# A change to a kernel

A Trainium2 kernel in raw Bass. Each change is traced through the code before it is run; then its result is given, and at the end why.

## The inputs

From the reference program:

~~~python
kernel_name = 'mk_cond_resid_d2_seqx_r4_6ac99e'
_drawn_inputs = setup_inputs
def setup_inputs(seed: int=0):
    np.random.seed(seed)
    _w = jnp.asarray
    def _rec_inputs():
        import jax
        import jax.numpy as jnp
        _rk = jax.random.key(seed)
        x = -0.000125 + 0.9999 * jax.random.normal(jax.random.fold_in(_rk, 1), (16, 256, 256), jnp.float32)
        _lenS = 256 - jax.random.randint(jax.random.fold_in(_rk, 7), (16,), 0, max(1, 256 // 4) + 1, jnp.int32)
        _lenS2 = 256 - jax.random.randint(jax.random.fold_in(_rk, 8), (16,), 0, max(1, 256 // 4) + 1, jnp.int32)
        cond_1024 = jax.random.uniform(jax.random.fold_in(_rk, 11), (16, 256), jnp.float32, 0.0, 0.999927)
        return (x, cond_1024)
    x, cond_1024 = _rec_inputs()
    def _L0_cond_setup():
        import jax, jax.numpy as jnp
        import numpy as np
        DT = 0.001
        key = jax.random.key(seed)
        k1, k2 = jax.random.split(key)
        inputs = jax.random.normal(k1, (16, 512, 256), dtype=jnp.float32)
        initial_state = jax.random.uniform(k2, (16, 256), dtype=jnp.float32)
        return {'inputs': inputs, 'initial_state': initial_state}
    _L0_cond_all = _L0_cond_setup()
    _L0_cond_in = {k: v for k, v in _L0_cond_all.items() if k in ()}
    del _L0_cond_all
    def _L1_cond_setup():
        import jax, jax.numpy as jnp
        import numpy as np
        D, HS, HE, E, K = (256, 512, 256, 8, 2)
        B, T = (4, 256)
        N_SHARED = 1
        key = jax.random.key(seed)
        ks = jax.random.split(key, 9)
        g = lambda k, shape, s: jax.random.normal(k, shape, jnp.float32) * s
        return {'x': g(ks[0], (B, T, D), 1.0), 't_emb': g(ks[1], (B, D), 1.0), 'router_W': g(ks[2], (2 * D, E), 0.01), 'router_bias': jnp.zeros((E,), jnp.float32), 'w1': g(ks[3], (D, HS), 0.02), 'w3': g(ks[4], (D, HS), 0.02), 'w2': g(ks[5], (HS, D), 0.02), 'W1e': g(ks[6], (E, D, HE), 0.02), 'W2e': g(ks[7], (E, HE, D), 0.02)}
    _L1_cond_all = _L1_cond_setup()
    _L1_cond_in = {k: v for k, v in _L1_cond_all.items() if k in ('router_W', 'router_bias', 'w1', 'w3', 'w2', 'W1e', 'W2e')}
    del _L1_cond_all
    return {'x': x, 'cond_1024': cond_1024, 'L1_cond_router_W': _L1_cond_in['router_W'], 'L1_cond_router_bias': _L1_cond_in['router_bias'], 'L1_cond_w1': _L1_cond_in['w1'], 'L1_cond_w3': _L1_cond_in['w3'], 'L1_cond_w2': _L1_cond_in['w2'], 'L1_cond_W1e': _L1_cond_in['W1e'], 'L1_cond_W2e': _L1_cond_in['W2e']}
def setup_inputs(seed=0):
    import zlib
    import numpy as np
    out = dict(_drawn_inputs(seed))
    spreads = {'L1_cond_router_bias': (0.0, 0.646)}
    factors = {'L1_cond_router_W': 5.024, 'L1_cond_W1e': 4.891, 'L1_cond_W2e': 4.037}
    for name, (base, spread) in spreads.items():
        noise = np.random.default_rng([zlib.crc32(name.encode()), seed]).standard_normal(out[name].shape)
        drawn = base * np.exp(spread * noise) if base else spread * noise
        out[name] = jnp.asarray(drawn.astype(out[name].dtype))
    for name, factor in factors.items():
        out[name] = (out[name] * factor).astype(out[name].dtype)
    return out
~~~

## The kernel

This version passes the check below. Parts that the changes do not touch are left out, as marked.

~~~python
import concourse.bass as bass
from concourse import mybir
from contextlib import ExitStack
P = 128
T = 256
GT = 512
CHUNK = 1024
STAGE_END = (8, 24, 40, 72)
def build_spiking_moe(nc, x_t, cond_t, router_w, router_b, w_all, out, x_slots, y_rows):
    F32 = mybir.dt.float32
    F32R = mybir.dt.float32r
    I32 = mybir.dt.int32
    ALU = mybir.AluOpType
    ACT = mybir.ActivationFunctionType
    AX = mybir.AxisListType
    CC, _, N = x_t.shape
    C = CC * P
    NB = cond_t.shape[2]
    E = router_b.shape[0]
    NG = N // GT
    NS = NG // 2
    BG = GT // T
    TT = GT // P
    NT = N // P
    ROUTES = NG // 2
    RT = NT // ROUTES
    RB = NB // ROUTES
    SB = 4
    UP_S, EXP = 0, 2 * CHUNK
    SHARED_CHUNKS = EXP // CHUNK
    NCHUNK = SHARED_CHUNKS + E
    SPACE = N + P
    DUMMY = E * SPACE
    STEPS = STAGE_END[-1] // 2
    STAGES = len(STAGE_END)
    PADS = 15
# ... lines 37 to 42 stand in the diff
    W = BG * (T + 1)
    LONGEST = max(b - a for a, b in zip((0,) + STAGE_END, STAGE_END))
# ... lines 45 to 51 left out
    with ctx:
        def sb(name, shape, dt=F32):
            return ctx.enter_context(nc.sbuf_tensor(name, shape, dt))
        def sem(name):
            return ctx.enter_context(nc.semaphore(name))
# ... lines 57 to 65 stand in the diff
        x_hi = sb("x_hi", [P, CC, GT], F32R)
        x_lo = sb("x_lo", [P, CC, GT], F32R)
        parts = sb("parts", [P, 8, GT], F32R)
        works = sb("works", [P, 2 + SB, GT])
# ... lines 70 to 76 left out
        earlier = sb("earlier", [P, P])
        count = sb("count", [P, P])
        count_p = sb("count_p", [P, P])
        first_e = sb("first_e", [P, E + 1])
# ... lines 81 to 86 stand in the diff
        sel_2 = sb("sel_2", [P, RT, E])
        equal = sb("equal", [P, RT, E])
        weight = sb("weight", [P, RT, E])
        best = sb("best", [P, RT])
        first = sb("first", [P, RT])
        hot = sb("hot", [P, 2, NT, E])
        member = [sb(f"member{n}", [P, E, RT + 1]) for n in range(2)]
        prefix = sb("prefix", [P, E, RT + 1])
        slot_e = sb("slot_e", [P, E, RT])
# ... lines 96 to 107 stand in the diff
        done_t = sb("done_t", [P, E + 1])
        starts = sb("starts", [P, E + 1])
        ahead_t = sb("ahead_t", [P, E + 1])
        row_e = sb("row_e", [P, E + 1])
        row_d = sb("row_d", [P, E])
        taken = sb("taken", [P, E])
        past = sb("past", [P, LONGEST, E])
        past_d = sb("past_d", [P, LONGEST, E])
        past_n = sb("past_n", [P, LONGEST])
# ... lines 117 to 119 left out
        pad_i = sb("pad_i", [P, E], I32)
        chosen = sb("chosen", [P, 2, NT])
# ... lines 122 to 127 left out
        gate_m = sb("gate_m", [P, 2, NT])
        gate = sb("gate", [P, 2, NT])
        xt_hi = [parts[:, n, :].rearrange("p (c s) -> p c s", c=CC) for n in (0, 1)]
        xt_lo = [parts[:, n, :].rearrange("p (c s) -> p c s", c=CC) for n in (2, 3)]
# ... lines 132 to 138 stand in the diff
        all_sums = front[:, 1, :, :].rearrange("p c w -> p (c w)")
        all_floors = front[:, 2, :, :].rearrange("p c w -> p (c w)").bitcast(I32)
        all_spikes = front[:, 1, :, :].rearrange("p c (b t) -> p (c b) t", b=BG)[:, :, 0:T]
# ... lines 142 to 152 stand in the diff
        ps_x, ps_h = [ps[0], ps_d[0]], [ps[2], ps_d[1]]
        ps_r = ctx.enter_context(nc.psum_tensor("ps_r", [P, GT], F32))
        ps_t = ctx.enter_context(nc.psum_tensor("ps_t", [P, GT], F32))
        s_w = [sem(f"w_loaded{n}") for n in range(NCHUNK)]
# ... lines 157 to 160 left out
        s_const = sem("const_made")
# ... lines 162 to 171 left out
        s_x1 = sem("x1_made")
# ... lines 173 to 179 left out
        s_xev = sem("x1_rows_copied")
        s_route = sem("route_step")
        s_prefix = sem("prefixes_made")
        s_ranks = sem("ranks_summed")
        s_taken = sem("ranks_taken")
# ... lines 185 to 191 stand in the diff
        s_up = sem("up_done")
# ... lines 193 to 195 left out
        s_down = sem("down_done")
        s_base = sem("base_made")
        s_xg = [sem(f"tiles_loaded{n}") for n in range(XR)]
        s_ext = sem("exp_x_transposed")
# ... lines 200 to 204 left out
        s_ehhi = sem("exp_h_hi_made")
# ... lines 206 to 217 stand in the diff
        def rows_at(g):
            return TT * (g % NS)
        def home_of(g):
            return TT * (NS + g) if g < NS else TT * (g - NS)
        def stage_of(s):
            return sum(2 * s >= end for end in STAGE_END)
# ... lines 224 to 227 left out
        def _(sp):
            def load_x(g, c):
                n = g % 4
                if g >= 4:
                    sp.wait_ge(s_xhi, g - 3)
                    sp.wait_ge(s_xlo, g - 3)
                    sp.wait_ge(s_logit, g - 3)
# ... lines 235 to 241 stand in the diff
                    row_i[0:1, 2 * s:2 * s + 4], engines=[mybir.EngineType.SP], min_val=0,
                    max_val=DUMMY + (E - 1) * P)
                for n in range(4):
                    row_of[2 * s + n] = loaded[n]
                    row_of.pop(2 * s + n - 6, None)
            def clear_pads(a):
# ... lines 248 to 281 stand in the diff
            for k in range(SHARED_CHUNKS):
                load_w(k)
            sp.dma_start(w_down[:, :], w_all[:, NCHUNK * CHUNK:(NCHUNK + 1) * CHUNK]).then_inc(s_wdown, 16)
            sp.dma_start(rw[:, :, :], router_w).then_inc(s_small, 16)
            sp.dma_start(rb[:, :], router_b.partition_broadcast(P)).then_inc(s_small, 16)
            for g in range(1, 4):
# ... lines 288 to 316 stand in the diff
                nc.gpsimd.dma_start(w_lo[:, cols], w_all[:, cols], accum_op=ALU.add).then_inc(s_wlo[k], 16)
            def shared_step(g, n):
                if n in (0, 1, 2, 4):
                    pool.wait_ge(s_up, g * SB + (1, 2, 3, None, 4)[n])
                else:
                    pool.wait_ge(s_down, g * SB + (None, None, None, 1, None, 2, 3, 4)[n])
# ... lines 323 to 327 left out
            def scatter(r, first=0, end=RT):
                pool.wait_ge(s_slot, r + 1)
                for t in range(first, end):
                    g = (r * RT + t) // TT
                    if r < 2:
                        shared_step(1 + r + (t + 4) // 8, (t + 4) % 8)
                    else:
                        expert_step((3 if r == 2 else 10) + t // 2, t % 2 == 1)
                    pool.wait_ge(s_xev, 2 * g + 1 + t % TT // 2)
                    for k in range(2):
# ... lines 338 to 356 stand in the diff
            pool.wait_ge(s_const, 1)
            nc.gpsimd.memset(by_batch(mask[:, :])[:, :, 0:1], 0.0).then_inc(s_const, 1)
            nc.gpsimd.memset(ident[:, :], 0.0).then_inc(s_const, 1)
# ... lines 360 to 369 stand in the diff
                           allow_small_or_imprecise_dtypes=True).then_inc(s_const, 1)
            nc.gpsimd.iota(first_e[:, :], pattern=[[SPACE, E + 1]], base=0, channel_multiplier=0,
# ... lines 372 to 378 stand in the diff
                                    base=0, pattern=[[1, P]], channel_multiplier=-1).then_inc(s_const, 1)
            nc.gpsimd.memset(same_e[:, :, 0:1], 0.0).then_inc(s_const, 1)
            for k in range(SHARED_CHUNKS):
# ... lines 382 to 394 left out
            scatter(1, 0, 4)
# ... lines 396 to 412 stand in the diff
                act_e.wait_ge(s_x[g % 4][c], 16 * (g // 4 + 1))
                after(act_e, s_scan[c], g)
# ... lines 415 to 417 left out
            def round_up(g, c):
                act_e.wait_ge(s_cond, 16)
                act_e.wait_ge(s_scan[c], g + 1)
                after(act_e, s_spike, g)
                for b in range(BG):
                    nc.scalar.activation(by_batch(floors[c])[:, b, :], by_batch(sums[c])[:, b, :], ACT.Identity,
# ... lines 424 to 430 stand in the diff
            def split(g):
                act_e.wait_ge(s_x1, g + 1)
                after(act_e, s_up, g * SB)
                after(act_e, s_xlo, g)
                nc.scalar.activation(x_hi[:, :, :], x1k[g % 4][:, :, :], ACT.Copy).then_inc(s_xhi, 1)
            def split_first():
                act_e.wait_ge(s_x1, 1)
                for c in range(CC):
                    nc.scalar.activation(x_hi[:, c, :], x1k[0][:, c, :], ACT.Copy).then_inc(
                        s_xhi if c == CC - 1 else s_part, 1)
            def copy_rows(g, r):
                act_e.wait_ge(s_xt, 2 * g + r + 1)
# ... lines 443 to 450 stand in the diff
            def silu(g, b):
                act_e.wait_ge(s_up, g * SB + b + 1)
                after(act_e, s_hid, g * SB + b - 1)
                nc.scalar.activation(act[:, b % 2, :], ps[2 * (b % 2)][:, :], ACT.Silu).then_inc(s_act, 1)
            def cond_kept():
                act_e.wait_ge(s_cl, 1)
                nc.scalar.activation(cond_logit[:, :, :].rearrange("p b e -> p (b e)"), ps_r[:, PS_COND:GT],
                                     ACT.Copy).then_inc(s_clc, 1)
# ... lines 459 to 559 left out
            def experts():
                for s in range(STEPS + 3):
                    if s < STEPS:
                        act_e.wait_ge(s_ext, s + 1)
                        after(act_e, s_eup, s - 1)
                        nc.scalar.activation(xt_hi[s % 2].rearrange("p c s -> p (c s)"), ps_x[s % 2][:, :],
                                             ACT.Copy).then_inc(s_exhi, 1)
                    if 1 <= s <= STEPS:
                        act_e.wait_ge(s_eup, s)
                        after(act_e, s_eht, s - 2)
                        nc.scalar.activation(gelu[:, (s - 1) % 2, :], ps[1][:, :], ACT.Gelu).then_inc(s_ege, 1)
                    if 2 <= s <= STEPS + 1:
                        act_e.wait_ge(s_eht, s - 1)
                        after(act_e, s_edn, s - 3)
                        nc.scalar.activation(ht_hi[s % 2].rearrange("p c s -> p (c s)"), ps_h[s % 2][:, :],
# ... lines 575 to 582 stand in the diff
            make_rates(0, 0)
# ... lines 584 to 596 left out
            act_e.wait_ge(s_down, NS * SB)
            experts()
            act_e.wait_ge(s_eht, STEPS)
# ... lines 600 to 602 left out
        def _(dve):
            route_n = [0]
            gate_n = [0]
            def step_done(ins):
                route_n[0] += 1
                ins.then_inc(s_route, 1)
            def step_before():
                dve.wait_ge(s_route, route_n[0])
# ... lines 611 to 624 left out
            def spike(g):
                dve.wait_ge(s_floor, g + 1)
                rows = front[:, 2, :, :].rearrange("p c (b t) -> p (c b) t", b=BG).bitcast(I32)
# ... lines 628 to 678 left out
            def choose(r):
                tiles = slice(r * RT, (r + 1) * RT)
                dve.wait_ge(s_score, r + 1)
                step_done(nc.vector.tensor_tensor(sel[:, :, :], score[:, tiles, :],
                                                  rb[:, :].unsqueeze(1).to_broadcast([P, RT, E]), ALU.add))
# ... lines 684 to 689 stand in the diff
                yield from one_hot(r, 1, sel_2)
                step_before()
                step_done(nc.vector.tensor_tensor(member[r % 2][:, :, 1:RT + 1],
# ... lines 693 to 697 left out
                nc.vector.tensor_tensor_scan(prefix[:, :, :].rearrange("p e t -> p (e t)"),
                                             same_e[:, :, :].rearrange("p e t -> p (e t)"),
                                             member[r % 2][:, :, :].rearrange("p e t -> p (e t)"), 0.0,
                                             ALU.mult, ALU.add).then_inc(s_prefix, 1)
                yield 0.25
            def place(r):
                tiles = slice(r * RT, (r + 1) * RT)
# ... lines 705 to 729 left out
            def tile_list(n):
# ... lines 731 to 763 left out
                step_before()
                step_done(nc.vector.tensor_reduce(past_r[:, 0:m], past_d[:, 0:m, :], axis=AX.X, op=ALU.add))
                yield 0.35
# ... lines 767 to 772 stand in the diff
                    yield 0.2
# ... lines 774 to 785 stand in the diff
                    yield 0.2
                    step_before()
                    step_done(nc.vector.scalar_tensor_tensor(taken[:, :], taken[:, :], 0.0, left[:, 1:E + 1],
                                                             ALU.max, ALU.min))
                    yield 0.2
# ... lines 791 to 823 stand in the diff
                    ins.then_inc(s_gate, 1)
# ... lines 825 to 837 stand in the diff
                need_last()
                done(nc.vector.tensor_scalar(denom_e[:, :], denom[:, :], 1e-9, None, ALU.add))
                done(nc.vector.tensor_scalar(big[:, :], denom[:, :], 1e-9, None, ALU.is_gt))
# ... lines 841 to 857 left out
            def split_lo(g):
                dve.wait_ge(s_xhi, g + 1)
                nc.vector.tensor_tensor(x_lo[:, :, :], x1k[g % 4][:, :, :], x_hi[:, :, :].bitcast(F32),
                                        ALU.subtract).then_inc(s_xlo, 1)
            def split_first():
                for c in range(CC):
# ... lines 864 to 867 left out
                    nc.vector.tensor_tensor(x_lo[:, c, :], x1k[0][:, c, :], x_hi[:, c, :].bitcast(F32),
                                            ALU.subtract).then_inc(s_xlo if c == CC - 1 else s_part, 1)
            def finish(g):
                dve.wait_ge(s_down, (g + 1) * SB)
                dve.wait_ge(s_xev, 2 * (g + 1))
                if g < NS:
# ... lines 874 to 893 stand in the diff
                    last.then_inc(s_cmid if k == 0 else s_comb, 1)
            def stream():
# ... lines 896 to 935 left out
                yield 0.8
# ... lines 937 to 947 stand in the diff
                    (1.3, 1.6, 1.6, 1.6, 1.6, 1.3, 1.3, 1.3, 5.3),
# ... lines 949 to 955 left out
            def shared(g, fill):
# ... lines 957 to 964 stand in the diff
                    if b == SB - 1 and g + 1 < NG and g + 1 != NS:
                        split_lo(g + 1)
                    fill(g, 2 * b + 1)
# ... lines 968 to 994 stand in the diff
                        dve.wait_ge(s_exhi, s + 1)
                        after(dve, s_eup, s - 1)
# ... lines 997 to 1002 stand in the diff
                        dve.wait_ge(s_ehhi, s - 1)
                        after(dve, s_edn, s - 3)
                        nc.vector.tensor_tensor(ht_lo[s % 2].rearrange("p c s -> p (c s)"), ps_h[s % 2][:, :],
                                                ht_hi[s % 2].rearrange("p c s -> p (c s)").bitcast(F32),
                                                ALU.subtract).then_inc(s_ehlo, 1)
# ... lines 1008 to 1010 left out
            dve.wait_ge(s_const, CONSTS)
# ... lines 1012 to 1022 left out
            for c in range(CC):
                nc.vector.tensor_tensor(cond_rw[:, c, :, :], cond[:, c, :].unsqueeze(2).to_broadcast([P, NB, E]),
                                        rw[:, CC + c, :].unsqueeze(1).to_broadcast([P, NB, E]),
                                        ALU.mult).then_inc(s_crw, 1)
# ... lines 1027 to 1036 left out
            for g in range(NS, NG):
                if g > NS:
# ... lines 1039 to 1046 stand in the diff
                nc.tensor.matmul(out, x_hi, w_hi, start=start, stop=False, skip_group_check=True)
                nc.tensor.matmul(out, x_lo, w_hi, start=False, stop=False, skip_group_check=True)
# ... lines 1049 to 1062 left out
            def down(g, b):
                pe.wait_ge(s_hid, g * SB + b + 1)
# ... lines 1065 to 1092 left out
            def ranks(r):
                pe.wait_ge(s_prefix, r + 1)
                after(pe, s_taken, 2 * r)
                dst = ps_r[:, PS_RANK:PS_TOTAL].rearrange("p (e t) -> p e t", e=E)
                nc.tensor.matmul(dst, earlier[:, :], member[r % 2][:, :, 1:RT + 1], start=True, stop=False)
                nc.tensor.matmul(dst, mask[:, 1:P + 1], prefix[:, :, 0:RT], start=False, stop=True)
                nc.tensor.matmul(ps_r[:, PS_TOTAL:PS_TOTAL + E], mask[:, 1:P + 1], prefix[:, :, RT],
                                 start=True, stop=True).then_inc(s_ranks, 1)
# ... lines 1101 to 1156 left out
            def load_experts(s):
                if s == 0 or stage_of(s - 1) < stage_of(s):
                    pe.wait_ge(s_list, stage_of(s) + 1)
                _, loaded = nc.values_load_multi_w_load_instructions(
                    exp_i[0:1, 2 * s:2 * s + 4], engines=[mybir.EngineType.PE],
                    min_val=0, max_val=(E - 1) * CHUNK)
# ... lines 1163 to 1174 left out
            def to_channels(s):
# ... lines 1176 to 1181 left out
                last.then_inc(s_ext, 1)
            def experts_beside(s):
# ... lines 1184 to 1194 left out
                    to_rows(6, 1)
# ... lines 1196 to 1203 stand in the diff
                pe.wait_ge(s_hid, NS * SB)
                for s in range(STEPS + 3):
                    if s % 2 == 0 and s < STEPS:
                        load_experts(s)
                    if s == 1:
                        pe.wait_ge(s_base, 2 * NS)
                    if s < STEPS:
                        to_channels(s)
                    if 1 <= s <= STEPS:
                        pe.wait_ge(s_exlo, s)
                        after(pe, s_ege, s - 1)
                        products(ps[1], xt_hi[(s - 1) % 2], xt_lo[(s - 1) % 2], s - 1, 0).then_inc(s_eup, 1)
# ... lines 1216 to 1243 left out
def kernel(**inputs):
# ... lines 1245 to 1249 left out
    B, seq, C = x.shape
    CC = C // P
    N = B * seq
    w1, w3, w2 = f["L1_cond_w1"], f["L1_cond_w3"], f["L1_cond_w2"]
    w1e, w2e = f["L1_cond_W1e"], f["L1_cond_W2e"]
    E = w1e.shape[0]
# ... lines 1256 to 1274 left out
    F32 = mybir.dt.float32
# ... lines 1276 to 1283 stand in the diff
~~~

## The check

Each version is built for the chip and then run in the instruction-level simulator with its race detector on. The run must end, and the outputs must be finite and agree with the reference within bounds. A version can fail by a data race, a semaphore race, a deadlock, NaN or inf, wrong values, a read of memory that it has not written, or a refusal by the build. The simulator fills memory that was never written with NaN and refuses most reads of bytes that still belong to an earlier tile.

## Change 1, to the kernel above

~~~diff
--- before.py
+++ after.py
@@ -37,6 +37,8 @@
     XR = 4
     UNITS = NT // 2
     YR = 5
+    YB = 10
+    CW = C + 2
     DT = 0.001
     PER_SPIKE = 999.99993896484375
     THIRD = 1.0 / 3.0
@@ -57,9 +59,9 @@
         w_hi = sb("w_hi", [P, NCHUNK * CHUNK], F32R)
         w_lo = sb("w_lo", [P, NCHUNK * CHUNK], F32R)
         w_down = sb("w_down", [P, CHUNK])
-        base = sb("base", [P, NT, C])
+        base = sb("base", [P, NT, CW])
         w_raw_s = base[:, NT - 4 * SHARED_CHUNKS:NT, :].rearrange("p (k t) c -> p k (t c)", k=SHARED_CHUNKS)
-        xg = sb("xg", [P, XR, 2, C])
+        xg = sb("xg", [P, XR, 2, CW])
         w_raw_e = xg[:, :, :, :].rearrange("p (k r) u c -> p k (r u c)", k=2)
         x1k = [sb(f"x1_{n}", [P, CC, GT]) for n in range(4)]
         front = sb("front", [P, 3, CC, W])
@@ -81,6 +83,7 @@
         back_e = sb("back_e", [P, E])
         same_e = sb("same_e", [P, E, RT + 1])
         zeros = sb("zeros", [P, C])
+        nowhere = sb("nowhere", [P, 2 * E, 2])
         logit = sb("logit", [P, RT, E])
         score = sb("score", [P, NT, E])
         sel = sb("sel", [P, RT, E])
@@ -96,12 +99,9 @@
         hot_s = sb("hot_s", [P, 2, RT, E])
         slot_f = sb("slot_f", [P, 2, NT])
         slot_i = sb("slot_i", [P, 2, NT], I32)
-        y_i = sb("y_i", [P, 2, NT], I32)
-        turn = sb("turn", [P, E, STAGES])
-        shift = sb("shift", [P, 1 + E * STAGES])
-        hot_s_flat = hot_s[:, :, :, :].rearrange("p k t e -> p (k t e)")
-        shift_d = hot_s_flat[:, 0:E * STAGES]
-        shift_s = hot_s_flat[:, E * STAGES:E * STAGES + 2 * NT]
+        token = sb("token", [P, NT])
+        tile_e = sb("tile_e", [P, 2 * STEPS])
+        y_row = sb("y_row", [P, 2 * STEPS], I32)
         n_i = sb("n_i", [P, 2, E], I32)
         t_i = sb("t_i", [P, E], I32)
         left = sb("left", [P, E + 1])
@@ -132,7 +132,7 @@
         ht_hi = [parts[:, n, :].rearrange("p (c s) -> p c s", c=CC) for n in (4, 5)]
         ht_lo = [parts[:, n, :].rearrange("p (c s) -> p c s", c=CC) for n in (6, 7)]
         act, hid = works[:, 0:2, :], works[:, 2:2 + SB, :]
-        gelu, y_sb = works[:, 0:2, :], works[:, 2:4, :]
+        gelu = works[:, 0:2, :]
         rates = [front[:, 0, c, :] for c in range(CC)]
         sums = [front[:, 1, c, :] for c in range(CC)]
         floors = [front[:, 2, c, :].bitcast(I32) for c in range(CC)]
@@ -142,11 +142,11 @@
         def by_batch(row):
             return row.rearrange("p (b t) -> p b t", b=BG)
         front_flat = front[:, :, :, :].rearrange("p n c w -> p (n c w)")
-        turned = [front_flat[:, n * NT * E * STAGES:(n + 1) * NT * E * STAGES].rearrange(
-            "p (t s) -> p t s", t=NT) for n in range(2)]
-        first_hid = front_flat[:, 0:2 * GT].rearrange("p (b s) -> p b s", b=2)
-        hot_g = front_flat[:, 0:2 * NT * E].rearrange("p (k t e) -> p k t e", k=2, t=NT)
-        yv = [xg[:, 2 * n:2 * n + 2, :, :].rearrange("p r u c -> p (r u) c") for n in range(2)]
+        more = front_flat[:, 0:6 * GT].rearrange("p (b s) -> p b s", b=6)
+        first_hid = more[:, 4:6, :]
+        y_sb = [works[:, 2 + n, :] for n in range(SB)] + [more[:, n, :] for n in range(YB - SB)]
+        hot_g = [past, past_d]
+        yv = [w_raw_e[:, n, 0:CHUNK].rearrange("p (q c) -> p q c", q=4) for n in range(2)]
         yv += [front_flat[:, n * 4 * C:(n + 1) * 4 * C].rearrange("p (q c) -> p q c", q=4) for n in range(YR - 2)]
         ps = [ctx.enter_context(nc.psum_tensor(f"ps{n}", [P, GT], F32)) for n in range(4)]
         ps_d = [ctx.enter_context(nc.psum_tensor(f"ps_d{n}", [P, GT], F32)) for n in range(2)]
@@ -185,7 +185,7 @@
         s_slot = sem("slots_made")
         s_list = sem("tile_list_made")
         s_gate = sem("gate_step")
-        s_yidx = sem("y_index_step")
+        s_yrow = sem("y_rows_found")
         s_scat = [sem(f"x1_rows_scattered{n}") for n in range(ROUTES)]
         s_dummy = sem("dummy_rows_cleared")
         s_pad = sem("pad_rows_cleared")
@@ -206,12 +206,13 @@
         s_ehlo = sem("exp_h_lo_made")
         s_edn = sem("exp_down_done")
         s_ey = sem("exp_y_copied")
-        s_yst = [sem(f"y_stored{n}") for n in range(2)]
-        s_yv = [sem(f"y_gathered{n}") for n in range(YR)]
+        s_yst = [sem(f"y_scattered{n}") for n in range(YB)]
+        s_yv = [sem(f"y_loaded{n}") for n in range(YR)]
         s_cmid = sem("first_choice_added")
         s_comb = sem("unit_summed")
         s_out = sem("out_stored")
-        CONSTS, GATE_STEPS, Y_STEPS = 19, 11, 8
+        UNIT_AT = (0, 1, 2, 3, 4, 5, 6, 7, 8, 9, 10, 11, 14, 15, 12, 13)
+        CONSTS, GATE_STEPS = 21, 12
         def after(engine, semaphore, value):
             if value > 0:
                 engine.wait_ge(semaphore, value)
@@ -235,7 +236,7 @@
                     sp.wait_ge(s_xt, 2 * (g - 3))
                 sp.dma_start(x1k[n][:, c, :], x_t[c, :, bass.ds(g * GT, GT)]).then_inc(s_x[n][c], 16)
             def load_w(k):
-                sp.dma_start(w_raw_s[:, k, :], w_all[:, k * CHUNK:(k + 1) * CHUNK]).then_inc(s_w[k], 16)
+                sp.dma_start(w_raw_s[:, k, 0:CHUNK], w_all[:, k * CHUNK:(k + 1) * CHUNK]).then_inc(s_w[k], 16)
             row_of = {}
             def load_rows(s):
                 _, loaded = nc.values_load_multi_w_load_instructions(
@@ -248,34 +249,43 @@
                 sp.wait_ge(s_list, STAGES)
                 sp.wait_ge(s_const, CONSTS)
                 _, loaded = nc.values_load_multi_w_load_instructions(
-                    pad_i[0:1, a:a + 4], engines=[mybir.EngineType.SP], min_val=0, max_val=DUMMY - P)
-                for n in range(4):
-                    sp.dma_start(x_slots[bass.ds(loaded[n], P), :], zeros[:, :]).then_inc(s_pad, 16)
+                    pad_i[0:1, a:a + 2], engines=[mybir.EngineType.SP], min_val=0, max_val=DUMMY - P)
+                for n in range(2):
+                    sp.dma_start(x_slots[bass.ds(loaded[n], P), 0:C], zeros[:, :]).then_inc(s_pad, 16)
+                    sp.dma_start(x_slots[bass.ds(loaded[n], P), C:CW], nowhere[:, a + n, :]).then_inc(s_pad, 16)
             def load_tiles(s):
                 n = stage_of(s)
                 if s == 0 or stage_of(s - 1) < n:
                     sp.wait_ge(s_list, n + 1)
                     sp.wait_ge(s_scat[n], 16 * 2 * RT)
                     if n == STAGES - 1:
-                        sp.wait_ge(s_dummy, 16)
-                        sp.wait_ge(s_pad, 16 * E)
+                        sp.wait_ge(s_dummy, 32)
+                        sp.wait_ge(s_pad, 32 * E)
                 if s < XR:
                     sp.wait_ge(s_wneg, NCHUNK)
                 if s % 2 == 0:
                     load_rows(s)
                 after(sp, s_ext, s - XR + 1)
+                after(sp, s_yrow, 2 * (s - XR + 1))
                 for u in range(2):
                     sp.dma_start(xg[:, s % XR, u, :], x_slots[bass.ds(row_of[2 * s + u], P), :]
                                  ).then_inc(s_xg[s % XR], 16)
-            def store_y(s):
-                sp.wait_ge(s_ey, s + 1)
-                sp.dma_start(y_rows[bass.ds(s * 2 * P, 2 * P), :].rearrange("(u p) c -> p u c", p=P),
-                             y_sb[:, s % 2, :].rearrange("p (u c) -> p u c", u=2)).then_inc(s_yst[s % 2], 16)
-            def store_out(u):
-                sp.wait_ge(s_comb, u + 1)
+            def load_y(n):
+                u = UNIT_AT[n]
+                after(sp, s_comb, n - YR + 1)
+                if n == YR - 1:
+                    sp.wait_ge(s_down, NS * SB + 2)
+                sp.dma_start(yv[n % YR].rearrange("p (t k) c -> p t k c", t=2),
+                             y_rows[bass.ds(u * 4 * P, 4 * P), :].rearrange("(t p k) c -> p t k c", t=2, p=P)
+                             ).then_inc(s_yv[n % YR], 16)
+            def store_out(n):
+                u = UNIT_AT[n]
+                sp.wait_ge(s_comb, n + 1)
+                if u // 2 == NG - 1:
+                    sp.wait_ge(s_base, u + 1)
                 at = home_of(u // 2) + 2 * (u % 2)
                 sp.dma_start(out[bass.ds(u * 2 * P, 2 * P), :].rearrange("(t p) c -> p t c", p=P),
-                             base[:, bass.ds(at, 2), :]).then_inc(s_out, 16)
+                             base[:, bass.ds(at, 2), 0:C]).then_inc(s_out, 16)
             load_x(0, 0)
             sp.dma_start(cond[:, :, :], cond_t).then_inc(s_cond, 16)
             load_x(0, 1)
@@ -288,29 +298,38 @@
                 for c in range(CC):
                     load_x(g, c)
             sp.wait_ge(s_const, CONSTS)
-            sp.dma_start(x_slots[bass.ds(DUMMY, E * P), :].rearrange("(p t) c -> p t c", p=P),
-                         zeros[:, :].unsqueeze(1).to_broadcast([P, E, C])).then_inc(s_dummy, 16)
+            dummy = x_slots[bass.ds(DUMMY, E * P), :].rearrange("(t p) c -> p t c", p=P)
+            sp.dma_start(dummy[:, :, 0:C], zeros[:, :].unsqueeze(1).to_broadcast([P, E, C])).then_inc(s_dummy, 16)
+            sp.dma_start(dummy[:, :, C:CW], nowhere[:, E:2 * E, :]).then_inc(s_dummy, 16)
             for g in range(4, NG):
                 for c in range(CC):
                     load_x(g, c)
             for s in range(3):
                 load_tiles(s)
-            for s in range(STEPS + 3):
-                if s >= 3:
-                    store_y(s - 3)
-                if s + 3 < STEPS:
-                    load_tiles(s + 3)
-                if s in (PADS, PADS + 1):
-                    clear_pads(4 * (s - PADS))
-            for u in range(UNITS):
-                store_out(u)
+            for s in range(3, STEPS):
+                load_tiles(s)
+                if PADS <= s < PADS + E // 2:
+                    clear_pads(2 * (s - PADS))
+            for n in range(YB):
+                sp.wait_ge(s_yst[n], 32 * len(range(n, STEPS, YB)))
+            sp.wait_ge(s_ext, STEPS)
+            sp.wait_ge(s_yrow, 2 * STEPS)
+            for n in range(YR):
+                load_y(n)
+            for n in range(UNITS):
+                if UNIT_AT[n] // 2 < NG - 1:
+                    store_out(n)
+                if n + YR < UNITS:
+                    load_y(n + YR)
+            store_out(UNIT_AT.index(UNITS - 2))
+            store_out(UNIT_AT.index(UNITS - 1))
             sp.wait_ge(s_out, 16 * UNITS)
         @block.gpsimd
         def _(pool):
             def load_w(k):
                 if k >= SHARED_CHUNKS + 2:
                     pool.wait_ge(s_wneg, k - 1)
-                nc.gpsimd.dma_start(w_raw_e[:, k % 2, :], w_all[:, k * CHUNK:(k + 1) * CHUNK]).then_inc(s_w[k], 16)
+                nc.gpsimd.dma_start(w_raw_e[:, k % 2, 0:CHUNK], w_all[:, k * CHUNK:(k + 1) * CHUNK]).then_inc(s_w[k], 16)
             def add_w(k):
                 cols = slice(k * CHUNK, (k + 1) * CHUNK)
                 pool.wait_ge(s_wneg, k + 1)
@@ -338,19 +357,13 @@
                         nc.gpsimd.indirect_dma_start(
                             x_slots, bass.IndirectOffsetOnAxis(ap=slot_i[:, k, r * RT + t:r * RT + t + 1], axis=0),
                             base[:, rows_at(g) + t % TT, :], None).then_inc(s_scat[r], 16)
-            def gather_y(u):
-                par = u % YR
-                after(pool, s_comb, u - YR + 1)
-                if u == 2:
-                    pool.wait_ge(s_down, NS * SB + 2)
-                for t in range(2):
-                    if 2 * u + t >= 4:
-                        shared_step(NS + (2 * u + t - 4) // 8, (2 * u + t - 4) % 8)
-                    for k in range(2):
-                        nc.gpsimd.indirect_dma_start(
-                            yv[par][:, 2 * t + k, :], None, y_rows,
-                            bass.IndirectOffsetOnAxis(ap=y_i[:, k, 2 * u + t:2 * u + t + 1], axis=0)
-                        ).then_inc(s_yv[par], 16)
+            def scatter_y(s):
+                pool.wait_ge(s_ey, s + 1)
+                pool.wait_ge(s_yrow, 2 * (s + 1))
+                for u in range(2):
+                    nc.gpsimd.indirect_dma_start(
+                        y_rows, bass.IndirectOffsetOnAxis(ap=y_row[:, 2 * s + u:2 * s + u + 1], axis=0),
+                        y_sb[s % YB][:, u * C:(u + 1) * C], None).then_inc(s_yst[s % YB], 16)
             nc.gpsimd.memset(mask[:, :], 1.0).then_inc(s_const, 1)
             nc.gpsimd.memset(by_batch(rates[0])[:, :, 0:1], 0.0).then_inc(s_const, 1)
             nc.gpsimd.memset(by_batch(rates[1])[:, :, 0:1], 0.0).then_inc(s_const, 1)
@@ -360,10 +373,12 @@
             nc.gpsimd.memset(earlier[:, :], 1.0).then_inc(s_const, 1)
             nc.gpsimd.memset(same_e[:, :, :], 1.0).then_inc(s_const, 1)
             nc.gpsimd.memset(zeros[:, :], 0.0).then_inc(s_const, 1)
+            nc.gpsimd.memset(nowhere[:, :, :], 0.0).then_inc(s_const, 1)
             nc.gpsimd.memset(member[0][:, :, 0:1], 0.0).then_inc(s_const, 1)
             nc.gpsimd.memset(done_t[:, :], 0.0).then_inc(s_const, 1)
             nc.gpsimd.memset(left[:, :], 0.0).then_inc(s_const, 1)
-            nc.gpsimd.memset(shift[:, 0:1], 0.0).then_inc(s_const, 1)
+            nc.gpsimd.iota(token[:, :], pattern=[[2 * P, NT]], base=0, channel_multiplier=2,
+                           allow_small_or_imprecise_dtypes=True).then_inc(s_const, 1)
             nc.gpsimd.iota(count[:, :], pattern=[[1, P]], base=0, channel_multiplier=0,
                            allow_small_or_imprecise_dtypes=True).then_inc(s_const, 1)
             nc.gpsimd.iota(count_p[:, :], pattern=[[P, P]], base=0, channel_multiplier=0,
@@ -372,7 +387,9 @@
                            allow_small_or_imprecise_dtypes=True).then_inc(s_const, 1)
             nc.gpsimd.iota(back_e[:, :], pattern=[[-1, E]], base=E, channel_multiplier=0,
                            allow_small_or_imprecise_dtypes=True).then_inc(s_const, 1)
-            pool.wait_ge(s_const, 16)
+            pool.wait_ge(s_const, 17)
+            nc.gpsimd.iota(nowhere[:, :, 0], pattern=[[P, 2 * E]], base=2 * N, channel_multiplier=1,
+                           allow_small_or_imprecise_dtypes=True).then_inc(s_const, 1)
             nc.gpsimd.affine_select(out=ident[:, :], in_=ident[:, :], compare_op=ALU.not_equal, fill=1.0,
                                     base=0, pattern=[[-1, P]], channel_multiplier=1).then_inc(s_const, 1)
             nc.gpsimd.affine_select(out=earlier[:, :], in_=earlier[:, :], compare_op=ALU.is_gt, fill=0.0,
@@ -396,17 +413,16 @@
             for k in range(SHARED_CHUNKS + 6, NCHUNK):
                 add_w(k)
             scatter(1, 4, RT)
-            for r in range(2, ROUTES):
-                scatter(r)
+            scatter(2)
+            scatter_y(0)
+            scatter_y(1)
+            scatter(3, 0, 4)
+            scatter_y(2)
+            scatter(3, 4, RT)
+            for s in range(3, STEPS):
+                scatter_y(s)
             for k in range(NCHUNK):
                 pool.wait_ge(s_wlo[k], 16)
-            for n in range(2):
-                pool.wait_ge(s_yst[n], 16 * STEPS // 2)
-            pool.wait_ge(s_ext, STEPS)
-            pool.wait_ge(s_gate, GATE_STEPS)
-            pool.wait_ge(s_yidx, Y_STEPS)
-            for u in range(UNITS):
-                gather_y(u)
         @block.scalar
         def _(act_e):
             def make_rates(g, c):
@@ -424,7 +440,7 @@
                                          bias=cond[:, c, BG * g + b:BG * g + b + 1]).then_inc(s_int[c], 1)
             def split_w(k):
                 act_e.wait_ge(s_w[k], 16)
-                raw = w_raw_s[:, k, :] if k < SHARED_CHUNKS else w_raw_e[:, k % 2, :]
+                raw = w_raw_s[:, k, 0:CHUNK] if k < SHARED_CHUNKS else w_raw_e[:, k % 2, 0:CHUNK]
                 cols = slice(k * CHUNK, (k + 1) * CHUNK)
                 nc.scalar.activation(w_hi[:, cols], raw, ACT.Copy)
                 nc.scalar.activation(w_lo[:, cols], raw, ACT.Copy, scale=-1.0).then_inc(s_wneg, 1)
@@ -443,8 +459,8 @@
                 if g >= NS:
                     act_e.wait_ge(s_scat[(g - NS) // 2], 16 * 2 * RT)
                     act_e.wait_ge(s_base, 2 * (g - NS + 1))
-                nc.scalar.activation(base[:, bass.ds(rows_at(g) + 2 * r, 2), :].rearrange("p t c -> p (t c)"),
-                                     ps_t[:, :], ACT.Copy).then_inc(s_xev, 1)
+                nc.scalar.activation(base[:, bass.ds(rows_at(g) + 2 * r, 2), 0:C],
+                                     ps_t[:, :].rearrange("p (t c) -> p t c", t=2), ACT.Copy).then_inc(s_xev, 1)
             def scores(r):
                 act_e.wait_ge(s_lsum, r + 1)
                 nc.scalar.activation(score[:, r * RT:(r + 1) * RT, :], logit[:, :, :], ACT.Sigmoid).then_inc(s_score, 1)
@@ -575,8 +591,10 @@
                                              ACT.Copy).then_inc(s_ehhi, 1)
                     if 3 <= s:
                         act_e.wait_ge(s_edn, s - 2)
-                        after(act_e, s_yst[(s - 3) % 2], 16 * ((s - 3) // 2))
-                        nc.scalar.activation(y_sb[:, (s - 3) % 2, :], ps[3][:, :], ACT.Copy).then_inc(s_ey, 1)
+                        after(act_e, s_yst[(s - 3) % YB], 32 * ((s - 3) // YB))
+                        if s - 3 == SB:
+                            act_e.wait_ge(s_x1, NG)
+                        nc.scalar.activation(y_sb[(s - 3) % YB], ps[3][:, :], ACT.Copy).then_inc(s_ey, 1)
                     if s == STEPS + 2:
                         silu(NS, 0)
                     experts_beside(s)
@@ -684,6 +702,14 @@
                 yield 0.2
                 yield from one_hot(r, 0, sel)
                 step_before()
+                if r >= 2:
+                    dve.wait_ge(s_scat[r - 2], 16 * 2 * RT)
+                rows = slice(rows_at(2 * r), rows_at(2 * r) + RT)
+                step_done(nc.vector.tensor_copy(base[:, rows, C + 1], first[:, :]))
+                yield 0.2
+                step_done(nc.vector.tensor_copy(base[:, rows, C], token[:, tiles]))
+                yield 0.2
+                step_before()
                 step_done(nc.vector.scalar_tensor_tensor(sel_2[:, :, :], hot[:, 0, tiles, :], -1.0e30, sel[:, :, :],
                                                          ALU.mult, ALU.add))
                 yield 0.2
@@ -767,6 +793,8 @@
                 step_done(nc.vector.tensor_scalar(exp_i[:, a:b], past_n[0:1, 0:m], E - 1.0, float(CHUNK),
                                                   ALU.min, ALU.mult))
                 yield 0.2
+                step_done(nc.vector.tensor_scalar(tile_e[:, a:b], past_n[:, 0:m], -1.0, float(E), ALU.mult, ALU.add))
+                yield 0.2
                 if last:
                     step_done(nc.vector.scalar_tensor_tensor(pad_i[:, :], n_i[:, n % 2, :], -(P - 1.0), first_e[:, 0:E],
                                                              ALU.add, ALU.add))
@@ -774,12 +802,6 @@
                 step_before()
                 nc.vector.scalar_tensor_tensor(row_i[:, a:b], past_r[0:1, 0:m], row_e[0:1, 0:1], count_p[0:1, 0:m],
                                                ALU.add, ALU.add).then_inc(s_list, 1)
-                yield 0.2
-                step_done(nc.vector.tensor_scalar(shift[:, 1:].rearrange("p (e n) -> p e n", e=E)[:, :, n], row_e[:, 0:E],
-                                                  -1.0, float(a * P), ALU.mult, ALU.add))
-                yield 0.2
-                step_done(nc.vector.scalar_tensor_tensor(turn[:, :, n], done_t[:, 0:E], float(P), first_e[:, 0:E],
-                                                         ALU.mult, ALU.add))
                 yield 0.2
                 if not last:
                     step_done(nc.vector.tensor_scalar(taken[:, :], starts[:, 0:E], -1.0, float(m), ALU.mult, ALU.add))
@@ -791,33 +813,6 @@
                     step_before()
                     step_done(nc.vector.tensor_tensor(done_t[:, 0:E], done_t[:, 0:E], taken[:, :], ALU.add))
                     yield 0.2
-            def y_index():
-                dve.wait_ge(s_route, route_n[0])
-                dve.wait_ge(s_x1, NG)
-                dve.wait_ge(s_gate, GATE_STEPS)
-                nc.vector.tensor_tensor(shift_d[:, :], shift[:, 1:], shift[:, 0:E * STAGES],
-                                        ALU.subtract).then_inc(s_yidx, 1)
-                yield 0.2
-                for k in range(2):
-                    nc.vector.tensor_tensor(turned[k], slot_f[:, k, :].unsqueeze(2).to_broadcast([P, NT, E * STAGES]),
-                                            turn[:, :, :].rearrange("p e n -> p (e n)").unsqueeze(1)
-                                            .to_broadcast([P, NT, E * STAGES]), ALU.is_ge).then_inc(s_yidx, 1)
-                    yield 1.2
-                for k in range(2):
-                    dve.wait_ge(s_yidx, 2 + k)
-                    nc.vector.tensor_tensor(turned[k], turned[k],
-                                            shift_d[:, :].unsqueeze(1).to_broadcast([P, NT, E * STAGES]),
-                                            ALU.mult).then_inc(s_yidx, 1)
-                    yield 1.2
-                for k in range(2):
-                    dve.wait_ge(s_yidx, 4 + k)
-                    nc.vector.tensor_reduce(shift_s[:, k * NT:(k + 1) * NT], turned[k], axis=AX.X,
-                                            op=ALU.add).then_inc(s_yidx, 1)
-                    yield 1.2
-                dve.wait_ge(s_yidx, Y_STEPS - 1)
-                nc.vector.tensor_tensor(y_i[:, :, :].rearrange("p k t -> p (k t)"), shift_s[:, :],
-                                        slot_f[:, :, :].rearrange("p k t -> p (k t)"), ALU.add).then_inc(s_yidx, 1)
-                yield 0.2
             def gates():
                 def done(ins):
                     gate_n[0] += 1
@@ -825,13 +820,13 @@
                 def need_last():
                     dve.wait_ge(s_gate, gate_n[0])
                 dve.wait_ge(s_route, route_n[0])
-                dve.wait_ge(s_x1, NG)
                 for k in range(2):
-                    done(nc.vector.tensor_tensor(hot_g[:, k, :, :], hot[:, k, :, :], score[:, :, :], ALU.mult))
+                    done(nc.vector.tensor_tensor(hot_g[k][:, :, :], hot[:, k, :, :], score[:, :, :], ALU.mult))
                     yield 0.4
                 need_last()
-                done(nc.vector.tensor_reduce(chosen[:, :, :], hot_g[:, :, :, :], axis=AX.X, op=ALU.add))
-                yield 0.7
+                for k in range(2):
+                    done(nc.vector.tensor_reduce(chosen[:, k, :], hot_g[k][:, :, :], axis=AX.X, op=ALU.add))
+                    yield 0.4
                 need_last()
                 done(nc.vector.tensor_tensor(denom[:, :], chosen[:, 0, :], chosen[:, 1, :], ALU.add))
                 yield 0.2
@@ -874,20 +869,27 @@
                     dve.wait_ge(s_wneg, SHARED_CHUNKS)
                 else:
                     dve.wait_ge(s_scat[g // 2], 16 * 2 * RT)
+                if g == NG - 1:
+                    dve.wait_ge(s_comb, UNIT_AT.index(UNITS - 1) + 1)
                 for d in range(2):
-                    rows = base[:, bass.ds(rows_at(g) + 2 * d, 2), :].rearrange("p t c -> p (t c)")
-                    home = base[:, bass.ds(home_of(g) + 2 * d, 2), :].rearrange("p t c -> p (t c)")
-                    nc.vector.scalar_tensor_tensor(home, ps_d[d][:, :], THIRD, rows,
+                    rows = base[:, bass.ds(rows_at(g) + 2 * d, 2), 0:C]
+                    home = base[:, bass.ds(home_of(g) + 2 * d, 2), 0:C]
+                    nc.vector.scalar_tensor_tensor(home, ps_d[d][:, :].rearrange("p (t c) -> p t c", t=2), THIRD, rows,
                                                    ALU.mult, ALU.add).then_inc(s_base, 1)
-            def unit(u):
-                par, seen, at = u % YR, u // YR + 1, home_of(u // 2) + 2 * (u % 2)
-                dve.wait_ge(s_base, 2 * (u // 2 + 1))
-                dve.wait_ge(s_yv[par], 4 * 16 * seen)
+            def unit(n):
+                u = UNIT_AT[n]
+                par, seen, at = n % YR, n // YR + 1, home_of(u // 2) + 2 * (u % 2)
+                if u // 2 < NG - 1:
+                    dve.wait_ge(s_base, 2 * (u // 2 + 1))
+                else:
+                    dve.wait_ge(s_scat[u // 4], 16 * 2 * RT)
+                dve.wait_ge(s_gate, GATE_STEPS)
+                dve.wait_ge(s_yv[par], 16 * seen)
                 for k in range(2):
                     if k == 1:
-                        dve.wait_ge(s_cmid, u + 1)
+                        dve.wait_ge(s_cmid, n + 1)
                     for t in range(2):
-                        tile = base[:, at + t, :]
+                        tile = base[:, at + t, 0:C]
                         last = nc.vector.scalar_tensor_tensor(tile, yv[par][:, 2 * t + k, :],
                                                               gate[:, k, 2 * u + t:2 * u + t + 1], tile,
                                                               ALU.mult, ALU.add)
@@ -937,11 +939,10 @@
                 yield from keep_logits(3)
                 yield 2.4
                 yield from choose(3)
-                yield 2.4
+                yield 3.4
                 yield from place(3)
                 yield from tile_list(3)
                 yield from gates()
-                yield from y_index()
             aside = stream()
             FILL = ((0.0, 0.7, 2.2, 1.6, 1.6, 1.3, 1.6, 1.4, 3.3),
                     (0.0, 1.1, 1.6, 1.6, 1.2, 1.2, 1.2, 1.2, 4.8),
@@ -957,8 +958,10 @@
                 for b in range(SB):
                     dve.wait_ge(s_act, g * SB + b + 1)
                     after(dve, s_down, g * SB + b + 1 - SB)
-                    if g == NS + 1 and b < 2:
-                        dve.wait_ge(s_yst[b], 16 * STEPS // 2)
+                    if g == NS and b < 2:
+                        dve.wait_ge(s_yst[8 + b], 32 * len(range(8 + b, STEPS, YB)))
+                    elif g == NS or (g == NS + 1 and b < 2):
+                        dve.wait_ge(s_yst[b], 32 * len(range(b, STEPS, YB)))
                     nc.vector.tensor_tensor(hid_of(g, b), act[:, b % 2, :], ps[2 * (b % 2) + 1][:, :],
                                             ALU.mult).then_inc(s_hid, 1)
                     fill(g, 2 * b)
@@ -968,27 +971,11 @@
             def fill_early(g, at):
                 beside(FILL[g][at + 1])
             def fill_late(g, at):
-                if g == 4 and at == 5:
-                    unit(0)
-                elif g == 4 and at == 7:
-                    unit(1)
-                    unit(2)
-                elif g == 5 and at in (1, 3):
-                    unit(3 + at // 2)
-                elif g == 5 and at == 5:
-                    unit(5)
-                elif g == 5 and at == 7:
-                    unit(6)
-                elif g == 6 and at in (1, 3):
-                    unit(7 + at // 2)
-                elif g == 6 and at == 5:
-                    unit(9)
-                elif g == 6 and at == 7:
-                    unit(10)
-                elif g == 7 and at in (1, 3):
-                    unit(11 + at // 2)
-                elif g == 7 and at == 5:
-                    unit(13)
+                n = {(4, 3): 0, (4, 4): 1, (4, 5): 2, (4, 7): 3, (5, 1): 4, (5, 3): 5, (5, 4): 6, (5, 5): 7,
+                     (5, 7): 8, (6, 1): 9, (6, 3): 10, (6, 5): 11, (6, 7): 12, (7, 1): 13, (7, 3): 14,
+                     (7, 5): 15}.get((g, at))
+                if n is not None:
+                    unit(n)
             def experts():
                 for s in range(STEPS + 2):
                     if s < STEPS:
@@ -997,6 +984,14 @@
                         nc.vector.tensor_tensor(xt_lo[s % 2].rearrange("p c s -> p (c s)"), ps_x[s % 2][:, :],
                                                 xt_hi[s % 2].rearrange("p c s -> p (c s)").bitcast(F32),
                                                 ALU.subtract).then_inc(s_exlo, 1)
+                    if s < STEPS:
+                        if s == 0 or stage_of(s - 1) < stage_of(s):
+                            dve.wait_ge(s_list, stage_of(s) + 1)
+                        for u in range(2):
+                            nc.vector.scalar_tensor_tensor(
+                                y_row[:, 2 * s + u:2 * s + u + 1], xg[:, s % XR, u, C + 1:C + 2],
+                                tile_e[:, 2 * s + u:2 * s + u + 1], xg[:, s % XR, u, C:C + 1],
+                                ALU.not_equal, ALU.add).then_inc(s_yrow, 1)
                     if s > 0:
                         beside(EXPERT_FILL[s < 13])
                     if 2 <= s:
@@ -1039,8 +1034,6 @@
                     finish(g - 1)
                 shared(g, fill_late)
             finish(NG - 1)
-            unit(14)
-            unit(15)
         @block.tensor
         def _(pe):
             def three(out, x_hi, x_lo, w_hi, w_lo, start, stop):
@@ -1196,8 +1189,8 @@
                 elif s == 6:
                     to_rows(7, 0)
                 elif s == 8:
+                    ranks(3)
                     to_rows(7, 1)
-                    ranks(3)
             def experts():
                 for k in range(SHARED_CHUNKS, NCHUNK):
                     w_ready(k)
@@ -1276,8 +1269,8 @@
     aps = [nc.dram_tensor(n, a.shape, mybir.dt.from_np(a.dtype), kind="ExternalInput").ap() for n, a in arrays.items()]
     out = nc.dram_tensor("out", (N, C), F32, kind="ExternalOutput").ap()
     slots = E * (N + P) + E * P
-    x_slots = nc.dram_tensor("x_slots", (slots, C), F32, kind="Internal").ap()
-    y_rows = nc.dram_tensor("y_rows", (STAGE_END[-1] * P, C), F32, kind="Internal").ap()
+    x_slots = nc.dram_tensor("x_slots", (slots, C + 2), F32, kind="Internal").ap()
+    y_rows = nc.dram_tensor("y_rows", (2 * N + 2 * E * P + P, C), F32, kind="Internal").ap()
     build_spiking_moe(nc, *aps, out, x_slots, y_rows)
     r = run_bass_kernel_spmd(nc, [arrays], core_ids=[0])
     return r.results[0]["out"].reshape(B, seq, C)
~~~

### Trace

1. Hunks in order.
- Constants YB=10, CW=258.
- `base` [P,32,258] and `xg` [P,4,2,258]. New: `nowhere`, `token`, `tile_e`, `y_row`; `y_i`, `turn`, `shift` go.
- `y_sb` becomes ten 512-wide buffers (works 2..5, front 0..3071); `hot_g` becomes `past`, `past_d`; `yv` is re-cut.
- Semaphores: `s_yst` ×10, `s_yrow`; CONSTS 21, GATE_STEPS 12, UNIT_AT.
- SP: pads cleared in pairs with a marker DMA, dummy rows in (t p) order, `load_y`, new store order.
- Pool: `scatter_y` replaces `gather_y`; nowhere/token constants; scatter(3) split.
- ACT: column-sliced copies, y ring wait.
- DVE: two copies in `choose`, `tile_e`, gates on 12 steps, reordered units, y_row per step.
- PE: `ranks(3)` before `to_rows(7, 1)`. DRAM: wider x_slots, larger y_rows.

2. Sizes: N=4096, NT=32, E=8, STEPS=36. w_raw_s is base tiles 24..31, 4·258=1032 per k, cut to 0:1024; w_raw_e also has 1032. Front holds 3·2·514=3084, and six buffers need 3072. LONGEST is 32, so `past` is [P,32,8], matching hot. SBUF growth is +1152 B against −516 B; the total has omitted terms and cannot be formed.

3. Constants: mask, two rates, mask column, ident, earlier, same_e, zeros, nowhere, member0, done_t, left, token, count, count_p, first_e, back_e make 17, matching `pool.wait_ge(s_const, 17)`. The nowhere iota, two affine_selects and the same_e column make 21. The nowhere iota therefore follows its memset, even across Q7 cores.

4. Are columns C and C+1 of base written before the scatter? `choose` copies `first` and `token` before the second one_hot overwrites `first`; both are step_done, and a step_before follows. Scatter waits `s_slot`, which comes later in the same chain. For r=2 the rows are 0..7 again, guarded by `s_scat[0]` at 256; r=3 uses 8..15 with s_scat[1]. ACT writes only 0:C, so the bytes are disjoint. Could waiting for s_scat[1] starve the pool? scatter(1) ends at shared_step(3,3), s_down 13, which shared(3) supplies before the experts.

5. Row arithmetic. token = 2(128t+p). tile_e = 8−past_n, and `first` should be 8−e by back_e (one_hot is omitted). y_row = (first≠tile_e)+2·token, so the first choice gets k=0. load_y reads row 512u+256t+2p+k, which is the same row. All operands are [P,1] fp32 with int32 output, legal on VectorE.

6. Do pad and dummy writes collide in y_rows? A pad of expert j gives 8192+128j+p+1. For j=7, p=127 that is 9216, equal to dummy 0's p=0. But a partial tile needs at most 127 pad rows, p=0..126; a full tile reads none. The largest used pad row is 9215. Dummies have tile_e=0 and col1=0, so they add nothing: 9216..10239, below 10368. Their (t p) layout gives distinct rows to up to eight dummy tiles. The collision is unreachable.

7. y_row ordering: DVE waits s_exhi, which follows PE's s_ext and thus the xg load. tile_e precedes a step_before and s_list, and a wait on s_list opens each stage. Such a list was already needed for the tile load, so no new self-wait. Reloading xg at s=4 needs s_yrow≥2, which is step 0 complete.

8. y ring. Copy y=10 waits s_yst[0]≥32; y=20 waits 64; y=35 waits s_yst[5]≥96, for 5, 15, 25. Two DMAs give 32 each time. y=4 first enters front behind `s_x1, NG`; PE's to_rows(7,0) at s=6 presumably needs that x1 already. Pool: y=12 at ACT iteration 15 waits scatter_y(2), behind scatter(3,0,4) with expert steps 10 and 11; y=13 waits scatter_y(3), behind expert step 13. Even a wait on the down product of step 13 would be met before copy 13, so no cycle.

9. Release of ring buffers: hid(4,0..1) lie in more[4:6], guarded by s_yst[8], [9] at 96; hid(4,2..3) by [2], [3] at 128; hid(5,0..1) by [0], [1] at 128. SP waits every ring total before reading y_rows, as a completion count must be waited on for DMA-written data (the Trainium skill's DMA page). yv[4] overlays first_hid and waits s_down≥18; yv[0], yv[1] wait s_ext 36 and s_yrow 72.

10. Pads: each expert adds 32 to s_pad, 256 in all, equal to 32·E; dummy gives 32. clear_pads runs after load 15..18, before load 20 needs it. Its s_list≥4 is now waited after load 15 instead of 18, so tile_list(3) must be issued by DVE step 15. scatter(3) is paced from step 10, which suggests it is; EXPERT_FILL is omitted.

11. PE `ranks(3)` at s=8 needs s_prefix 4 while DVE can go no further than iteration 8. Each choose adds 0.4 of fill and each tile_list loses 0.2, a drift near 1.0 before choose(3)'s prefix. The position within s=8 is otherwise unchanged, and the swap only removes a wait before it. The omitted budgets leave this slack open; the same holds for earlier ranks, with smaller drift.

12. Units. n=0 at (4,3) up to n=15 at (7,5). n=8 (u=8, group 4) runs after finish(4); n=10 after finish(5); n=14 (u=12) after finish(6). u=14, 15 run before finish(7) and wait s_scat[3]; finish(7) waits s_comb 14 and adds onto them. Stores of 14, 15 wait s_base 15, 16. load_y(5) waits s_comb 1; s_yv is 16·seen with one DMA each. Sixteen stores give 256. No circular wait appears: load_y(4) needs s_down 18, while units 0..3 need only loads issued before it.

13. Gates: two products, two reduces, eight remaining steps, 12 by the new constant. `past` is free by s_route. fill_late never runs the stream, so it has to be drained before unit(0).

14. Weighing: no definite fault. The riskiest new access is the y copy into a ring overlaying hid and front, closed by the s_yst totals and `s_x1, NG`. The residual danger is a hang from shifted fill budgets around ranks and the earlier list wait. The forecast is a pass.

Verdict before the run: it passes the check (chance of passing: 75 in 100).

### Result

The version passed the check.

## Why change 1 passed

A near version failed with a data race:

~~~text
RaceCondition: Single-core race (core 0)
WRITE(y_rows) without proper synchronization with prior op WRITE(y_rows) that updates y_scattered0 to 80, but this WRITE only waited on y_scattered0 >= 64. Both are SDMA packets (numbered per (queue, engine) ring, over the whole run, in the order their producers registered them): prior is packet #122 on SWDGE queue 0 (qPoolDynamic) engine 7; current is packet #131 on SWDGE queue 0 (qPoolDynamic) engine 8: different SDMA engines of one queue, and nothing but a waited semaphore orders packets across engines. Remedy: wait the earlier DMA's semaphore before issuing the later one, or keep every pac [cut]
[cut]
~~~

From that version to this one (the hunks that bear on the fault; 8 others are left out):

~~~diff
--- before.py
+++ after.py
@@ -83,5 +83,6 @@
         back_e = sb("back_e", [P, E])
         same_e = sb("same_e", [P, E, RT + 1])
-        zeros = sb("zeros", [P, CW])
+        zeros = sb("zeros", [P, C])
+        nowhere = sb("nowhere", [P, 2 * E, 2])
         logit = sb("logit", [P, RT, E])
         score = sb("score", [P, NT, E])
@@ -248,7 +250,8 @@
                 sp.wait_ge(s_const, CONSTS)
                 _, loaded = nc.values_load_multi_w_load_instructions(
-                    pad_i[0:1, a:a + 4], engines=[mybir.EngineType.SP], min_val=0, max_val=DUMMY - P)
-                for n in range(4):
-                    sp.dma_start(x_slots[bass.ds(loaded[n], P), :], zeros[:, :]).then_inc(s_pad, 16)
+                    pad_i[0:1, a:a + 2], engines=[mybir.EngineType.SP], min_val=0, max_val=DUMMY - P)
+                for n in range(2):
+                    sp.dma_start(x_slots[bass.ds(loaded[n], P), 0:C], zeros[:, :]).then_inc(s_pad, 16)
+                    sp.dma_start(x_slots[bass.ds(loaded[n], P), C:CW], nowhere[:, a + n, :]).then_inc(s_pad, 16)
             def load_tiles(s):
                 n = stage_of(s)
@@ -294,6 +299,7 @@
                     load_x(g, c)
             sp.wait_ge(s_const, CONSTS)
-            sp.dma_start(x_slots[bass.ds(DUMMY, E * P), :].rearrange("(t p) c -> p t c", p=P),
-                         zeros[:, :].unsqueeze(1).to_broadcast([P, E, CW])).then_inc(s_dummy, 16)
+            dummy = x_slots[bass.ds(DUMMY, E * P), :].rearrange("(t p) c -> p t c", p=P)
+            sp.dma_start(dummy[:, :, 0:C], zeros[:, :].unsqueeze(1).to_broadcast([P, E, C])).then_inc(s_dummy, 16)
+            sp.dma_start(dummy[:, :, C:CW], nowhere[:, E:2 * E, :]).then_inc(s_dummy, 16)
             for g in range(4, NG):
                 for c in range(CC):
@@ -365,4 +374,5 @@
             nc.gpsimd.memset(same_e[:, :, :], 1.0).then_inc(s_const, 1)
             nc.gpsimd.memset(zeros[:, :], 0.0).then_inc(s_const, 1)
+            nc.gpsimd.memset(nowhere[:, :, :], 0.0).then_inc(s_const, 1)
             nc.gpsimd.memset(member[0][:, :, 0:1], 0.0).then_inc(s_const, 1)
             nc.gpsimd.memset(done_t[:, :], 0.0).then_inc(s_const, 1)
@@ -378,6 +388,6 @@
             nc.gpsimd.iota(back_e[:, :], pattern=[[-1, E]], base=E, channel_multiplier=0,
                            allow_small_or_imprecise_dtypes=True).then_inc(s_const, 1)
-            pool.wait_ge(s_const, 16)
-            nc.gpsimd.iota(zeros[:, C:C + 1], pattern=[[1, 1]], base=2 * N, channel_multiplier=1,
+            pool.wait_ge(s_const, 17)
+            nc.gpsimd.iota(nowhere[:, :, 0], pattern=[[P, 2 * E]], base=2 * N, channel_multiplier=1,
                            allow_small_or_imprecise_dtypes=True).then_inc(s_const, 1)
             nc.gpsimd.affine_select(out=ident[:, :], in_=ident[:, :], compare_op=ALU.not_equal, fill=1.0,
@@ -1258,5 +1271,5 @@
     slots = E * (N + P) + E * P
     x_slots = nc.dram_tensor("x_slots", (slots, C + 2), F32, kind="Internal").ap()
-    y_rows = nc.dram_tensor("y_rows", (2 * N + 2 * P, C), F32, kind="Internal").ap()
+    y_rows = nc.dram_tensor("y_rows", (2 * N + 2 * E * P + P, C), F32, kind="Internal").ap()
     build_spiking_moe(nc, *aps, out, x_slots, y_rows)
     r = run_bass_kernel_spmd(nc, [arrays], core_ids=[0])
~~~

The easiest break is the scatter into `y_rows`: pad and dummy rows also carry a target row, and `scatter_y` puts no wait between the two scatters of a step and does not wait for the scatters of the steps just before it. `nowhere[:, :, 0]` starts at `2 * N` and steps by `P` per index. Pads of expert j land on 8192+128j+p+1 with p at most 126, and dummies on 9216 to 10239, all inside the 10368 rows. `nowhere[:, a + n, :]` and `nowhere[:, E:2 * E, :]` hand these out, so no two tiles share a row.

The near version wrote one marker column, `iota(zeros[:, C:C + 1], ...)` with base `2 * N`, for every pad and every dummy tile, into `2 * N + 2 * P` rows. Different tiles then wrote the same rows. In its message the prior write brings y_scattered0 to 80. That is the first of step 20's two scatters (steps 0 and 10 give 64), and the later write had waited only for 64. The message does not name the tiles; two pad or dummy tiles are likely. The rule comes from the message: only a waited semaphore orders packets of different engines. The DMA page agrees. `load_y` ends at row 8191, so the clashing rows are never read.

On a chip. No chip run of this version is shown, and a pass in the simulator leaves that open.

The trace in hindsight. The forecast was right. Step 6 decided it: it found the per-tile spill rows and closed the 9216 overlap through p at most 126. Recounted, 8192+896+126+1 = 9215 holds.

Step 5 is false in "(first≠tile_e)+2·token": `token` is already 2(128t+p), so the code adds it once. The row it then gives, 512u+256t+2p+k, is right.

Steps 2, 5, 7, 8, 10 and 11 leaned on omitted lines: the space total, `one_hot`, the waits in `to_rows`, the `tile_list` body, `expert_step` and the fill budgets. The pass settles the space, hang and value doubts of steps 2, 5, 8, 10 and 11 for this run.

To carry over. When a gather becomes an indirect scatter whose DMAs are in flight together, list the target row of every padding and dummy lane as well as the real ones. Check that no two unordered DMAs share a row, even a row nobody reads.
